# A change to a kernel

A Trainium2 kernel in raw Bass. Each change is traced through the code before it is run; then its result is given, and at the end why.

## The inputs

From the reference program:

~~~python
kernel_name = 'mk_adaln_d1_jaxref_r8_40161d'
_drawn_inputs = setup_inputs
def setup_inputs(seed: int=0):
    np.random.seed(seed)
    _w = jnp.asarray
    def _L0_attn_setup():
        import jax, jax.numpy as jnp
        import numpy as np
        B, L, E, H = (4, 128, 128, 16)
        D = E // H
        SPARSITY = 0.4
        NEG_INF = jnp.float32(-1e+30)
        key = jax.random.key(seed)
        ks = jax.random.split(key, 8)
        s = 0.02
        return {'hidden_states': jax.random.normal(ks[0], (B, L, E), jnp.float32), 'qkv_w': jax.random.normal(ks[1], (3 * E, E), jnp.float32) * s, 'qkv_b': jax.random.normal(ks[2], (3 * E,), jnp.float32) * s, 'r_w1': jax.random.normal(ks[3], (E // 4, E), jnp.float32) * s, 'r_b1': jax.random.normal(ks[4], (E // 4,), jnp.float32) * s, 'r_w2': jax.random.normal(ks[5], (H, E // 4), jnp.float32) * s, 'r_b2': jax.random.normal(ks[6], (H,), jnp.float32) * s}
    _L0_attn_in = _L0_attn_setup()
    def _L0_ffn_setup():
        import jax, jax.numpy as jnp
        import numpy as np
        B, T, D, E = (4, 128, 128, 8)
        HD = 4 * D
        key = jax.random.key(seed)
        k1, k2, k3, k4 = jax.random.split(key, 4)
        std = 0.5 * D ** (-0.5)
        bound = 3.0 ** 0.5 * std
        x = jax.random.normal(k1, (B, T, D), dtype=jnp.float32)
        router_w = jax.random.normal(k2, (E, D), dtype=jnp.float32) * 0.02
        expert_fc = jax.random.uniform(k3, (E, D, HD), dtype=jnp.float32, minval=-bound, maxval=bound)
        expert_proj = jax.random.normal(k4, (E, D, HD), dtype=jnp.float32) * 0.02
        return {'x': x, 'router_w': router_w, 'expert_fc': expert_fc, 'expert_proj': expert_proj}
    _L0_ffn_in = _L0_ffn_setup()
    _L0_c = _w((lambda *s: np.random.randn(*s).astype(np.float32) * 0.05)(1, 128))
    _L0_wmod = _w((lambda *s: np.random.randn(*s).astype(np.float32) * 0.05)(128, 6 * 128) * 128 ** (-0.5))
    _d = {'L0_attn_hidden_states': _L0_attn_in['hidden_states'], 'L0_attn_qkv_w': _L0_attn_in['qkv_w'], 'L0_attn_qkv_b': _L0_attn_in['qkv_b'], 'L0_attn_r_w1': _L0_attn_in['r_w1'], 'L0_attn_r_b1': _L0_attn_in['r_b1'], 'L0_attn_r_w2': _L0_attn_in['r_w2'], 'L0_attn_r_b2': _L0_attn_in['r_b2'], 'L0_ffn_router_w': _L0_ffn_in['router_w'], 'L0_ffn_expert_fc': _L0_ffn_in['expert_fc'], 'L0_ffn_expert_proj': _L0_ffn_in['expert_proj'], 'L0_c': _L0_c, 'L0_wmod': _L0_wmod}
    _x0 = _d['L0_attn_hidden_states']
    _d['L0_attn_hidden_states'] = jax.random.normal(jax.random.fold_in(jax.random.key(seed), 1), (1, 2048, 128), dtype=_x0.dtype)
    del _x0
    return _d
def setup_inputs(seed=0):
    import zlib
    import numpy as np
    out = dict(_drawn_inputs(seed))
    spreads = {}
    factors = {'L0_attn_qkv_w': 8.0,
     'L0_attn_qkv_b': 8.0,
     'L0_attn_r_w1': 8.0,
     'L0_attn_r_b1': 8.0,
     'L0_attn_r_w2': 8.0}
    for name, (base, spread) in spreads.items():
        noise = np.random.default_rng([zlib.crc32(name.encode()), seed]).standard_normal(out[name].shape)
        drawn = base * np.exp(spread * noise) if base else spread * noise
        out[name] = jnp.asarray(drawn.astype(out[name].dtype))
    for name, factor in factors.items():
        out[name] = (out[name] * factor).astype(out[name].dtype)
    return out
~~~

## The kernel

This version passes the check below. Parts that the changes do not touch are left out, as marked.

~~~python
import itertools
from contextlib import ExitStack
import concourse.bass as bass
from concourse import mybir
P = 128
F32 = mybir.dt.float32
BF16 = mybir.dt.bfloat16
FP16 = mybir.dt.float16
I32 = mybir.dt.int32
U32 = mybir.dt.uint32
ALU = mybir.AluOpType
ACT = mybir.ActivationFunctionType
AX = mybir.AxisListType
L = 2048
E = 128
H = 16
D = E // H
KEEP = int(L * 0.4)
NT = L // P
NP = H // 2
# ... lines 21 to 25 left out
STEPS = 13
# ... lines 27 to 33 left out
ROWS = 32
GROUPS = P // ROWS
CODES = GROUPS * BLOCKS
# ... lines 37 to 42 left out
RING = 3
# ... lines 44 to 66 left out
                ring.append(("unit", LEAD + UPC * n + j))
    return ring
RING_USE = ring_table()
# ... lines 70 to 76 stand in the diff
def constants():
    import numpy as np
    p = np.arange(P)
    cols = {}
    cols["ident"] = np.eye(P)
    cols["same_head"] = (p[:, None] % H == p[None, :] % H)
    cols["before"] = (p[:, None] % H == p[None, :] % H) & (p[:, None] // H < p[None, :] // H)
    cols["place"] = np.broadcast_to(np.arange(ROWS), (P, ROWS))
    u, js = np.arange(NT) // CHUNKS, np.arange(NT) % CHUNKS
# ... lines 86 to 91 left out
    cols["to_row"] = to_row.reshape(P, -1)
    add = np.zeros((P, NP, STEPS))
    for i in range(NP):
        add[:, i, :6] = 2 * i
        add[:, i, 7:] = 2 * i + 1
        add[:, i, 6] = np.where(p < REM, 2 * i, np.where(p >= GAP, 2 * i + 1, 1 << 20))
    cols["row_add"] = add.reshape(P, -1)
    cols["shift"] = (np.where(p % H % 2 == 0, 0, GAP) - 1.0 - NOT_KEPT)[:, None]
# ... lines 100 to 106 stand in the diff
    st = np.zeros((ROUNDS + 1, 4))
    for r in range(ROUNDS):
        st[r] = np.arange(4) * (2.0 ** -4) * 4.0 ** -r
    cols["steps"] = np.broadcast_to(st.reshape(1, -1), (P, 4 * (ROUNDS + 1)))
    at, n = {}, 0
    for k, v in cols.items():
        at[k] = (n, n + v.shape[1])
        n += v.shape[1]
    table = np.concatenate([np.asarray(v, np.float32) for v in cols.values()], axis=1)
    return np.ascontiguousarray(table), at
def build(nc, x, w_q, w_kv, b_q, b_kv, w_r1, b_r1, w_r2, b_r2, c_col, wmod, w_route, w_fc, w_proj, const, out):
    _, at = constants()
# ... lines 119 to 125 stand in the diff
        def ps(name, shape, dt=F32):
            return ctx.enter_context(nc.psum_tensor(name, shape, dt))
        def sem(name):
            return ctx.enter_context(nc.semaphore(name))
# ... lines 130 to 155 left out
        HT = sb("HT", [P, SLOT_TILES * P])
# ... lines 157 to 160 left out
        WE = sb("WE", [P, NE, 2 * HD])
        KV = sb("KV", [P, NT, 2 * E])
# ... lines 163 to 177 left out
        ABUF = sb("ABUF", [P, 2112])
# ... lines 179 to 191 left out
        QS = sb("QS", [P, 2, L], BF16)
# ... lines 193 to 208 left out
        gate = sb("gate", [P, 2, E])
        gsign = sb("gsign", [P, 2, E])
        gabs = sb("gabs", [P, 2, E])
        gneg = sb("gneg", [P, 2, E])
        one_cb = sb("one_cb", [P, 1])
# ... lines 214 to 220 stand in the diff
        OHB = sb("OHB", [P, NE * NT], BF16)
        TOT = sb("TOT", [P, NE, NT])
        CUM = sb("CUM", [P, 1 + NE * NT])
        EN = sb("EN", [P, 6, NE])
        ENI = sb("ENI", [P, 2, NE], I32)
# ... lines 226 to 240 stand in the diff
        RELU = flat[:, 5120:7168].rearrange("p (k c) -> p k c", k=2)
        RL, R2 = RELU[:, 0, :].rearrange("p (a c) -> p a c", a=2), RELU[:, 1, :].rearrange("p (a c) -> p a c", a=2)
        WFC, WPROJ = WB[:, :, 0:HD], WB[:, :, HD:]
        ST = ps("ST", [P, 2, 1024])
        SC = ps("SC", [P, RING, 512])
        OP = ps("OP", [P, 512])
        MP, MI = SC[:, 1, :], SC[:, 2, :]
        def bank(pos):
            return SC[:, pos % RING, :]
# ... lines 250 to 263 left out
        def cc(name):
            a, b = at[name]
            return C[:, a:b]
        ident, same_head, before = cc("ident"), cc("same_head"), cc("before")
# ... lines 268 to 279 left out
        mrow = sem("mrow")
        idx_ready = sem("idx_ready")
# ... lines 282 to 292 stand in the diff
        place_ready = sem("place_ready")
        init_pool = sem("init_pool")
# ... lines 295 to 301 left out
        v_step = sem("v_step")
        rec_ready = sem("rec_ready")
# ... lines 304 to 311 stand in the diff
        stats_ready = sem("stats_ready")
        std_ready = sem("std_ready")
# ... lines 314 to 343 left out
        hst_done = sem("hst_done")
        hst_ready = sem("hst_ready")
# ... lines 346 to 369 left out
        tail_step = sem("tail_step")
        xn2_ready = sem("xn2_ready")
# ... lines 372 to 377 left out
        gathered_early = sem("gathered_early")
        gathered_late = sem("gathered_late")
# ... lines 380 to 386 stand in the diff
            for g in range(4):
                sp.dma_start(X[:, 4 * g:4 * g + 4, :], x_t[:, 4 * g:4 * g + 4, :]).then_inc(x_in[g], 16)
                if g == 1:
                    sp.dma_start(C[:, :], const).then_inc(const_in, 16)
            for dst, src in ((WR1, w_r1), (WR2S, w_r2), (BR1, b_r1), (BR2, b_r2), (WQ, w_q), (WKV, w_kv), (BQ, b_q),
                             (WROUTE, w_route)):
                sp.dma_start(dst[:, :], src).then_inc(w_in, 16)
            sp.dma_start(BG[:, :, :, :], b_kv).then_inc(bias_in, 16)
            for g in range(4):
                sp.wait_ge(kv_ready, 2 * g + 2)
                sp.dma_start(kv_t[:, 4 * g:4 * g + 4, :], KV[:, 4 * g:4 * g + 4, :]).then_inc(kv_out, 16)
            for part in range(PARTS):
                sp.wait_ge(q_ready, 4 * part + 4)
                sp.dma_start(q_parts_dram[:, part, :, :], QP[:, part, :]).then_inc(qparts_out, 16)
            sp.wait_ge(qparts_out, 16 * PARTS)
            sp.wait_ge(qs_zero, 2)
# ... lines 403 to 408 left out
            def m_rows(n):
                c = n % NQ
                sp.wait_ge(mt_ready, n + 1)
# ... lines 412 to 418 left out
            sp.wait_ge(columns_ready, AHEAD)
            for n, w_part in enumerate((w_fc, w_proj)):
                sp.dma_start(WE[:, :, HD * n:HD * (n + 1)], w_part.rearrange("n p c -> p n c"))\
                    .then_inc(we_in, 16)
            for n in range(NCH):
                if n % NQ == 0 and 1 <= n // NQ < NP - 1:
                    sp.wait_ge(st_filled, KSTEPS * n)
# ... lines 426 to 443 stand in the diff
            nc.gpsimd.memset(G[:, :, :, :], 0.0).then_inc(pool_step, 1)
# ... lines 445 to 451 stand in the diff
                    c0 = 32 * j + H * u
                    nc.gpsimd.tensor_copy(WR2[32 * j:32 * j + RH, u, c0:c0 + H], WR2S[32 * j:32 * j + RH, :])\
# ... lines 454 to 456 left out
            holds = cc("holds")
            for b in range(2):
                nc.gpsimd.memset(KS[:, b, 0:12, KROWS:SROWS], 1.0).then_inc(pool_step, 1)
                pool.wait_ge(pool_step, next_step())
                nc.gpsimd.tensor_copy(KS[:, b, 12, KROWS:SROWS], holds.to_broadcast([P, PARTS])).then_inc(pool_step, 1)
# ... lines 462 to 470 left out
            nc.gpsimd.tensor_copy(place16[:, :, :], cc("place").rearrange("p (q a) -> p q a", a=1)
                                  .to_broadcast([P, ROWS, NT])).then_inc(place_ready, 1)
# ... lines 473 to 476 left out
            def gathers(i, tiles=range(STEPS), fetched=gathered):
# ... lines 478 to 481 left out
                for s in tiles:
                    if i >= 2:
                        pool.wait_ge(exp_done, KSTEPS * GATHER_FROM[i] + 2 * s + 1)
                    pool.indirect_dma_start(
                        G[:, i % 2, slot_of(s), :], None, kv_dram,
                        bass.IndirectOffsetOnAxis(ap=idx[:, i, s:s + 1].bitcast(U32), axis=0),
                        bounds_check=L * H - 1, oob_is_err=False).then_inc(fetched, 16)
            def prep(i):
# ... lines 490 to 497 left out
                nc.gpsimd.tensor_tensor(G[:, b, :, :], G[:, b, :, :], BG[:, i, :, :], ALU.add).then_inc(k_step, 1)
# ... lines 499 to 545 left out
            def columns(i):
# ... lines 547 to 551 left out
                shape = [P, NT * 2, CODES]
# ... lines 553 to 557 left out
                nc.gpsimd.tensor_scalar(by_code_of, by_code_of, 0.0, None, ALU.is_equal).then_inc(columns_late, 1)
                pool.wait_ge(columns_late, done + 2)
                nc.gpsimd.tensor_tensor(by_tile, by_tile, token.rearrange("p (t c) -> p t c", c=1)
                                        .to_broadcast([P, NT, 2 * CODES]), ALU.mult).then_inc(columns_late, 1)
# ... lines 562 to 585 left out
            pool.wait_ge(gate_ready, 1)
            pool.wait_ge(o_norm, 2 * (NP - 1))
            for g in range(4):
# ... lines 589 to 607 stand in the diff
            act.dma_start(WMOD[:, :], wmod).then_inc(mod_in, 16)
            act.wait_ge(mod_in, 32)
            nc.scalar.activation(csig[:, :], ccol[:, :], ACT.Sigmoid).then_inc(silu_ready, 1)
            for g in range(4):
                act.wait_ge(stats_ready, 8 * g + 8)
# ... lines 613 to 622 stand in the diff
                nc.scalar.activation(HT[:, 512 * g:512 * g + 512], ST[:, g // 2, 512 * (g % 2):512 * (g % 2) + 512],
                                     ACT.Identity, bias=mod_col[:, 0:1], scale=one_ca[:, 0:1])\
                    .then_inc(ht_ready, 1)
            act.wait_ge(w_in, 16 * 8)
            act.wait_ge(h1_done, 1)
            nc.scalar.activation(H1[:, :], SC[:, 0, :], ACT.Relu, bias=BR1[:, 0:1]).then_inc(h1_ready, 1)
            act.wait_ge(logit_done, 1)
            nc.scalar.activation(logit_sigmoid[:, :], SC[:, 1, 0:CT], ACT.Sigmoid, bias=BR2[:, 0:1]).then_inc(score0, 1)
# ... lines 631 to 649 left out
            def copy_rows(i):
# ... lines 651 to 653 left out
                nc.scalar.activation(rows16[:, :], tokens_of(i)[1], ACT.Copy, scale=float(H)).then_inc(rows_copied, 1)
# ... lines 655 to 680 left out
            def weights(n, k, weighed):
# ... lines 682 to 684 left out
                cols = 512 if k == 3 else 1024
                nc.scalar.activation(PR[:, k, 0:cols], ST[:, (KSTEPS * n + k) % 2, 0:cols], ACT.Exp,
                                     scale=float(D) ** -0.5).then_inc(exp_done, 1)
# ... lines 688 to 712 left out
            def turned2(g):
                act.wait_ge(xt2_done, g + 1)
                nc.scalar.activation(H2T[:, 512 * g:512 * g + 512], ST[:, g // 2, 512 * (g % 2):512 * (g % 2) + 512],
# ... lines 716 to 720 left out
                                     bias=eps[:, 0:1]).then_inc(std2_ready, 1)
                if g:
                    turned2(g - 1)
# ... lines 724 to 747 stand in the diff
            next_step = itertools.count(1).__next__
            v.memset(ones[:, :], 1.0).then_inc(dve_step, 1)
            dve.wait_ge(dve_step, next_step())
            v.memset(eps[:, :], EPS).then_inc(dve_step, 1)
            dve.wait_ge(dve_step, next_step())
            for r in (32, 96):
                v.memset(QS[r:r + 32, :, :].bitcast(F32), 0.0).then_inc(qs_zero, 1)
# ... lines 755 to 761 left out
            def normalize1(g):
# ... lines 763 to 765 left out
                for t in range(4 * g, 4 * g + 4):
                    v.tensor_scalar(XN[:, t, :], X[:, t, :], mv[:, t, 0:1], rstd[:, t:t + 1], ALU.subtract,
                                    ALU.mult).then_inc(xn_ready, 1)
# ... lines 769 to 771 left out
            v.tensor_tensor(silu[:, :], ccol[:, :], csig[:, :], ALU.mult).then_inc(dve_step, 1)
            dve.wait_ge(dve_step, next_step())
            v.tensor_scalar(silu_b[:, :], ones[:, :], silu[:, 0:1], None, ALU.mult).then_inc(silu_ready, 1)
# ... lines 775 to 782 left out
            v.tensor_scalar(one_ca[:, :], mod_col[:, 1:2], 1.0, None, ALU.add).then_inc(mod_ready, 1)
            normalize1(3)
            v.tensor_scalar(one_cb[:, :], mod_col[:, 4:5], 1.0, None, ALU.add).then_inc(dve_step, 1)
# ... lines 786 to 788 left out
            v.tensor_scalar(gsign[:, :, :].rearrange(g2), g_ps, 0.0, 2.0, ALU.is_ge, ALU.mult).then_inc(dve_step, 1)
            dve.wait_ge(dve_step, next_step())
            v.tensor_scalar(gneg[:, :, :].rearrange(g2), g_ps, -1.0, 0.25, ALU.mult, ALU.max).then_inc(dve_step, 1)
# ... lines 792 to 799 left out
            v.memset(TEI[:, SLOT_TILES:], 0).then_inc(dve_step, 1)
# ... lines 801 to 804 left out
            v.tensor_copy(lowerb[:, :], cc("lower")).then_inc(dve_step, 1)
# ... lines 806 to 808 left out
            v.tensor_scalar(minusb[:, :], ident, -1.0, None, ALU.mult).then_inc(init_dve, 1)
            v.tensor_copy(identb[:, :], ident).then_inc(init_dve, 1)
# ... lines 811 to 813 left out
            v.tensor_scalar(candidate[:, 0, :], steps[:, 0:4], 0.5, None, ALU.add).then_inc(dve_step, 1)
            dve.wait_ge(dve_step, next_step())
            for r in range(ROUNDS):
# ... lines 817 to 819 left out
                if r + 1 <= ROUNDS:
                    v.tensor_scalar(next_from[:, r, :], steps[:, 4 * (r + 1):4 * (r + 2)], candidate[:, r, 0:1], None,
                                    ALU.add).then_inc(dve_step, 1)
# ... lines 823 to 827 left out
                v.scalar_tensor_tensor(candidate[:, r + 1, :], reached[:, r:r + 1].to_broadcast([P, 4]),
                                       2.0 ** -4 * 4.0 ** -r, next_from[:, r, :], ALU.mult, ALU.add).then_inc(dve_step, 1)
                dve.wait_ge(dve_step, next_step())
            T = candidate[:, ROUNDS, 0:1]
# ... lines 832 to 874 left out
            def columns(i):
                shape = [P, NT * 2, CODES]
# ... lines 877 to 881 left out
                v.tensor_tensor(B1[:, i].rearrange("p t e c -> p t (e c)"), B0[:, i].rearrange("p t e c -> p t (e c)"),
                                token.rearrange("p (t c) -> p t c", c=1).to_broadcast([P, NT, 2 * CODES]),
                                ALU.mult).then_inc(columns_ready, 1)
            def onehot(i):
                if i >= 2:
                    dve.wait_ge(idx_mm, i - 1)
                shape = [P, 2, ROWS, NT]
                v.tensor_tensor(A1[:, i % 2, :, :, :], place16[:, :, :].rearrange("p q (a t) -> p a q t", a=1).to_broadcast(shape),
                                lo_of[:, 2 * i:2 * i + 2, :].rearrange("p e (q t) -> p e q t", q=1).to_broadcast(shape),
                                ALU.is_equal).then_inc(onehot_ready, 1)
            def index(i):
                dve.wait_ge(row_mm, i + 1)
                v.scalar_tensor_tensor(idx[:, i, :], tokens_of(i)[1], float(H),
                                       row_add[:, STEPS * i:STEPS * (i + 1)], ALU.mult, ALU.add).then_inc(idx_ready, 1)
# ... lines 896 to 903 left out
            def prep(tiles, count, landed, first, done):
# ... lines 905 to 910 left out
                v.tensor_tensor(G[:, 0, tiles, :], G[:, 0, tiles, :], BG[:, 0, tiles, :], ALU.add).then_inc(k_first, 1)
# ... lines 912 to 928 left out
            v.tensor_copy(KT[0:64, 0, :], SC[0:64, 1, :].bitcast(BF16)[:, 0:KTCOLS]).then_inc(kt_even, 1)
# ... lines 930 to 975 left out
            early_heads, last_heads = slice(0, E - 2 * D), slice(E - 2 * D, E)
            dve.wait_ge(gated, 4)
# ... lines 978 to 985 stand in the diff
                v.reciprocal(REC[:, 1, ts, :], OTS[:, 1, ts, D::16]).then_inc(tail_step, 1)
                dve.wait_ge(tail_step, next_tail())
                for e in range(2):
                    c0 = E - 2 * D + D * e
                    v.tensor_tensor(AT[:, ts, c0:c0 + D], OTS[:, 1, ts, 16 * e:16 * e + D],
                                    REC[:, 1, ts, e:e + 1].to_broadcast([P, 4, D]), ALU.mult).then_inc(tail_step, 1)
                    last = next_tail()
                dve.wait_ge(tail_step, last)
                v.tensor_tensor(GAT[:, ts, last_heads], AT[:, ts, last_heads],
                                gate[:, 0:1, last_heads].to_broadcast([P, 4, 2 * D]), ALU.mult).then_inc(tail_step, 1)
                dve.wait_ge(tail_step, next_tail())
                v.tensor_tensor(X2[:, ts, last_heads], GAT[:, ts, last_heads], X[:, ts, last_heads], ALU.add)\
                    .then_inc(x2_ready, 1)
            def statistics2(g):
                dve.wait_ge(x2_ready, 2 + g)
                for t in range(4 * g, 4 * g + 4):
                    v.bn_stats(stats[:, t, :], X2[:, t, :]).then_inc(stats2_ready, 1)
# ... lines 1003 to 1005 left out
            def normalize2(g):
                dve.wait_ge(std2_ready, g + 1)
                v.reciprocal(rstd[:, 4 * g:4 * g + 4], std[:, 4 * g:4 * g + 4]).then_inc(tail_step, 1)
                dve.wait_ge(tail_step, next_tail())
                for t in range(4 * g, 4 * g + 4):
                    v.tensor_scalar(XN2[:, t, 0:E], X2[:, t, :], mv[:, t, 0:1], rstd[:, t:t + 1], ALU.subtract,
                                    ALU.mult).then_inc(xn2_ready, 1)
# ... lines 1013 to 1027 left out
            v.tensor_reduce(LM[:, 1, :], te(LE[:, 1, :]), AX.X, ALU.add).then_inc(tail_step, 1)
            dve.wait_ge(tail_step, next_tail())
            v.reciprocal(LM[:, 2, :], LM[:, 1, :]).then_inc(tail_step, 1)
            dve.wait_ge(tail_step, next_tail())
            v.tensor_tensor(te(LE[:, 2, :]), te(LE[:, 1, :]), bc(LM[:, 2, :]), ALU.mult).then_inc(tail_step, 1)
            dve.wait_ge(tail_step, next_tail())
            v.tensor_reduce(LM[:, 3, :], te(LE[:, 2, :]), AX.X, ALU.max).then_inc(tail_step, 1)
            dve.wait_ge(tail_step, next_tail())
            v.tensor_tensor(te(LE[:, 3, :]), te(LE[:, 2, :]), bc(LM[:, 3, :]), ALU.is_equal).then_inc(tail_step, 1)
            dve.wait_ge(tail_step, next_tail())
            expert = cc("expert").rearrange("p (e t) -> p t e", e=NE)
            v.tensor_tensor(te(LE[:, 4, :]), te(LE[:, 3, :]), expert, ALU.mult).then_inc(tail_step, 1)
            dve.wait_ge(tail_step, next_tail())
            v.tensor_reduce(slotF[:, :], te(LE[:, 4, :]), AX.X, ALU.min).then_inc(tail_step, 1)
            dve.wait_ge(tail_step, next_tail())
            v.tensor_tensor(OH[:, :, :].rearrange("p e t -> p t e"), expert, bc(slotF[:, :]), ALU.is_equal)\
                .then_inc(tail_step, 1)
            dve.wait_ge(tail_step, next_tail())
# ... lines 1046 to 1051 stand in the diff
                                 ALU.mult, ALU.add).then_inc(tail_step, 1)
            dve.wait_ge(tail_step, next_tail())
            ends = CUM[:, NT::NT]
            starts = CUM[:, 0:NE * NT:NT]
            v.tensor_tensor(EN[:, 0, :], ends, starts, ALU.subtract).then_inc(tail_step, 1)
            dve.wait_ge(tail_step, next_tail())
            v.tensor_scalar(EN[:, 1, :], EN[:, 0, :], P - 1.0, None, ALU.add).then_inc(tail_step, 1)
            dve.wait_ge(tail_step, next_tail())
            v.tensor_copy(ENI[:, 0, :], EN[:, 1, :]).then_inc(tail_step, 1)
            dve.wait_ge(tail_step, next_tail())
            v.tensor_single_scalar(ENI[:, 1, :], ENI[:, 0, :], 7, ALU.logical_shift_right).then_inc(tail_step, 1)
            dve.wait_ge(tail_step, next_tail())
            v.tensor_copy(EN[:, 2, :], ENI[:, 1, :]).then_inc(tail_step, 1)
            dve.wait_ge(tail_step, next_tail())
            v.tensor_tensor_scan(EN[:, 3, :], ones[:, 0:NE], EN[:, 2, :], 0.0, ALU.mult, ALU.add)\
                .then_inc(tail_step, 1)
            dve.wait_ge(tail_step, next_tail())
            v.tensor_tensor(EN[:, 4, :], EN[:, 3, :], EN[:, 2, :], ALU.subtract).then_inc(tail_step, 1)
            dve.wait_ge(tail_step, next_tail())
            v.scalar_tensor_tensor(EN[:, 5, :], EN[:, 4, :], float(P), starts, ALU.mult, ALU.subtract)\
                .then_inc(tail_step, 1)
            dve.wait_ge(tail_step, next_tail())
            v.tensor_tensor(SLB[:, :, :].rearrange("p e t -> p (e t)"), CUM[:, 0:NE * NT], RANK, ALU.add)\
                .then_inc(tail_step, 1)
            dve.wait_ge(tail_step, next_tail())
            v.tensor_tensor(SLC[:, :, :], SLB[:, :, :],
                            EN[:, 5, :].rearrange("p (e a) -> p e a", a=1).to_broadcast([P, NE, NT]), ALU.add)\
                .then_inc(tail_step, 1)
            dve.wait_ge(tail_step, next_tail())
            v.tensor_tensor(SLB[:, :, :], SLC[:, :, :], OH[:, :, :], ALU.mult).then_inc(tail_step, 1)
            dve.wait_ge(tail_step, next_tail())
# ... lines 1083 to 1131 stand in the diff
            pe.wait_ge(const_in, 16)
            pe.wait_ge(silu_ready, 2)
            for c in range(6):
                last = mm(OP[:, c:c + 1], WMOD[:, P * c:P * c + P], silu[:, :], start=True, stop=True)
            for a, c in ((0, 2), (1, 5)):
                last = mm(OP[:, P + P * a:2 * P + P * a], silu_b[:, :], WMOD[:, P * c:P * c + P], start=True, stop=True)
# ... lines 1138 to 1152 left out
            mm(SC[:, 1, 0:CT], WR2[:, 1, :], H1[:, CT:2 * CT], start=False, stop=True).then_inc(logit_done, 1)
            pe.wait_ge(gate_ready, 1)
            def kv(n):
                if n >= 2:
                    pe.wait_ge(kv_ready, n - 1)
                to = [OP[:, :], MI][n % 2]
# ... lines 1159 to 1171 left out
            for r in range(ROUNDS):
                pe.wait_ge(search_dve, 3 * (r + 1))
                mm(SC[:, r % 2, 0:3], same_head16[:, :], counts[:, r, :], start=True, stop=True).then_inc(search_pe, 1)
# ... lines 1175 to 1180 left out
            mm(MP[:, 2:4], same_head, totals[:, :], start=True, stop=True).then_inc(pos_done, 1)
# ... lines 1182 to 1217 left out
            def ring(use):
# ... lines 1219 to 1223 left out
                kind, number = RING_USE[pos - RING]
                if kind == "turn":
                    pe.wait_ge(kt_ready, number)
                else:
                    pe.wait_ge(s_reduced, number + 1)
                return bank(pos)
            def score_unit(u):
# ... lines 1231 to 1235 left out
                to = ring(("unit", u))
# ... lines 1237 to 1246 left out
            def turn_k(i):
                to = bank16(RING_AT["turn", i])
# ... lines 1249 to 1375 left out
            for g in range(4):
                for t in range(4 * g, 4 * g + 4):
                    pe.wait_ge(xn2_ready, t + 1)
                    c0 = 512 * (g % 2) + P * (t % 4)
                    last = nc.tensor.transpose(ST[:, g // 2, c0:c0 + P], XN2[:, t, 0:E], ident)
                last.then_inc(xt2_done, 1)
                if g:
                    route(g - 1)
            route(3)
# ... lines 1385 to 1425 stand in the diff
    for e in range(2):
        at_keys[:, :, e:12:2, :] = bias[e::2][None, :, None, :]
# ... lines 1428 to 1430 left out
def kernel(**inputs):
    import numpy as np
# ... lines 1433 to 1438 left out
    arrays = {
# ... lines 1440 to 1445 left out
        "b_r1": np.tile(g["L0_attn_r_b1"], 4).reshape(P, 1),
        "w_r2": np.tile(g["L0_attn_r_w2"].T, (4, 1)),
        "b_r2": np.tile(g["L0_attn_r_b2"], CHUNKS).reshape(P, 1),
# ... lines 1449 to 1463 left out
~~~

## The check

Each version is built for the chip and then run in the instruction-level simulator with its race detector on. The run must end, and the outputs must be finite and agree with the reference within bounds. A version can fail by a data race, a semaphore race, a deadlock, NaN or inf, wrong values, a read of memory that it has not written, or a refusal by the build. The simulator fills memory that was never written with NaN and refuses most reads of bytes that still belong to an earlier tile.

## Change 1, to the kernel above

~~~diff
--- before.py
+++ after.py
@@ -70,7 +70,9 @@
 RING_AT = {use: pos for pos, use in enumerate(RING_USE)}
 NE = 8
 HD = 4 * E
-SLOT_TILES = NT + NE
+SLOT_TILES = NT + NE - 1
+FETCH = 8
+NOBODY = float(1 << 20)
 ROUNDS = 11
 CHUNKS = 8
 CT = L // CHUNKS
@@ -100,7 +102,8 @@
     holds = ((p < REM) | (p >= GAP))
     cols["holds"] = holds[:, None]
     cols["sum_groups"] = (p[:, None] % 32 == np.arange(32)[None, :])
-    cols["number"] = P * np.arange(NT)[None, :] + p[:, None]
+    cols["number"] = P * np.arange(NT)[None, :] + p[:, None] + 1
+    cols["lane"] = np.broadcast_to(np.arange(P), (P, P))
     cols["lower"] = (p[:, None] < p[None, :])
     cols["expert"] = np.broadcast_to(np.repeat(np.arange(NE), NT) - NE, (P, NE * NT))
     cols["slot_tile"] = np.broadcast_to(np.repeat(np.arange(SLOT_TILES), NE), (P, SLOT_TILES * NE))
@@ -119,7 +122,7 @@
     NCONST = const.shape[1]
     q_parts_dram = nc.dram_tensor("q_parts_dram", (H, PARTS, D, L), BF16, kind="Internal").ap()
     kv_dram = nc.dram_tensor("kv_dram", (L * H, 2 * D), F32, kind="Internal").ap()
-    slots_dram = nc.dram_tensor("slots_dram", (SLOT_TILES * P, E + 1), F32, kind="Internal").ap()
+    rows_dram = nc.dram_tensor("rows_dram", (L, 2 * E), F32, kind="Internal").ap()
     with ExitStack() as ctx:
         def sb(name, shape, dt=F32):
             return ctx.enter_context(nc.sbuf_tensor(name, shape, dt))
@@ -214,7 +217,6 @@
         WROUTE = sb("WROUTE", [P, NE])
         lowerb = sb("lowerb", [P, P], BF16)
         onesb = sb("onesb", [P, P], BF16)
-        zeros = sb("zeros", [P, E + 1])
         LM = sb("LM", [P, 4, NT])
         LE = sb("LE", [P, 6, P])
         OH = sb("OH", [P, NE, NT])
@@ -226,15 +228,22 @@
         SLB = sb("SLB", [P, NE, NT])
         SLC = sb("SLC", [P, NE, NT])
         slotF = sb("slotF", [P, NT])
-        slot = sb("slot", [P, NT], I32)
+        slot_int = sb("slot_int", [P, 3, NT], I32)
+        slot16 = sb("slot16", [P, 2, NT], FP16)
+        lane16 = sb("lane16", [P, P], FP16)
+        tile16 = sb("tile16", [P, SLOT_TILES], FP16)
+        number16 = sb("number16", [P, NT], FP16)
+        in_tile = sb("in_tile", [P, 2, NT, SLOT_TILES], FP16)
+        empty = sb("empty", [P, SLOT_TILES])
         owner = sb("owner", [P, SLOT_TILES], I32)
         TE = sb("TE", [P, SLOT_TILES, NE])
         TEF = sb("TEF", [P, SLOT_TILES])
         TEI = sb("TEI", [P, SLOT_TILES + 1], I32)
         X2 = X[:, :, :]
-        XN2 = ABUF[:, 0:NT * (E + 1)].rearrange("p (t e) -> p t e", e=E + 1)
+        XN2 = ABUF[:, 0:NT * E].rearrange("p (t e) -> p t e", e=E)
         GAT = KV[:, :, 0:E]
-        HS = KV[:, :, :].rearrange("p t c -> p (t c)")[:, 0:SLOT_TILES * (E + 1)].rearrange("p (t e) -> p t e", e=E + 1)
+        HS = KV[:, :, :]
+        at_lane = QS[:, 0, :].bitcast(FP16).rearrange("p (t q) -> p t q", q=P)
         H2T = AT[:, :, :].rearrange("p t e -> p (t e)")
         YS = flat[:, 0:SLOT_TILES * P].rearrange("p (t e) -> p t e", e=E)
         WB = flat[:, 3072:5120].rearrange("p (b c) -> p b c", b=2)
@@ -282,11 +291,7 @@
         we_in = sem("we_in")
         st_filled = sem("st_filled")
         x2_ready = sem("x2_ready")
-        out_in = sem("out_in")
-        scattered = sem("scattered")
-        slots_in = sem("slots_in")
         added = sem("added")
-        slots_zero = sem("slots_zero")
         wr2_zero = sem("wr2_zero")
         pool_step = sem("pool_step")
         wr2_in = sem("wr2_in")
@@ -304,8 +309,12 @@
         prepared0 = sem("prepared0")
         gate_ready = sem("gate_ready")
         gated = sem("gated")
-        slot_ready = sem("slot_ready")
         owner_ready = sem("owner_ready")
+        rows_out = sem("rows_out")
+        fetched = sem("fetched")
+        lanes_ready = sem("lanes_ready")
+        owner_done = sem("owner_done")
+        y_gated = sem("y_gated")
         y_ready = sem("y_ready")
         mod_in = sem("mod_in")
         silu_ready = sem("silu_ready")
@@ -380,7 +389,7 @@
         x_in = [sem(f"x_in_{g}") for g in range(4)]
         block = ctx.enter_context(nc.Block())
         x_t = x[0].rearrange("(t p) e -> p t e", p=P)
-        out_t = out[0].rearrange("(t p) e -> p t e", p=P)
+        rows_t = rows_dram.rearrange("(t p) e -> p t e", p=P)
         kv_t = kv_dram.rearrange("(t p h) d -> p t (h d)", p=P, h=H)
         @block.sync
         def _(sp):
@@ -426,18 +435,17 @@
                     load_q(n // NQ + 1)
                 if n + 1 < NCH:
                     m_rows(n + 1)
-            sp.wait_ge(x2_ready, 2 + 3)
-            sp.dma_start(out_t, X2).then_inc(out_in, 16)
-            sp.wait_ge(scattered, 16 * NT)
-            sp.dma_start(HS[:, :, :], slots_dram.rearrange("(t p) e -> p t e", p=P)).then_inc(slots_in, 16)
+            for g in range(4):
+                ts = slice(4 * g, 4 * g + 4)
+                sp.wait_ge(x2_ready, 2 + g)
+                sp.dma_start(rows_t[:, ts, E:2 * E], X2[:, ts, :]).then_inc(rows_out, 16)
+                sp.wait_ge(xn2_ready, 4 * g + 4)
+                sp.dma_start(rows_t[:, ts, 0:E], XN2[:, ts, :]).then_inc(rows_out, 16)
             sp.wait_ge(added, 16 * SLOT_TILES)
-            sp.wait_ge(slots_zero, 16)
         @block.gpsimd
         def _(pool):
             next_step = itertools.count(1).__next__
             nc.gpsimd.memset(WR2[:, :, :], 0.0).then_inc(wr2_zero, 1)
-            nc.gpsimd.memset(zeros[:, 0:E], 0.0).then_inc(wr2_zero, 1)
-            nc.gpsimd.memset(zeros[:, E:E + 1], float(1 << 20)).then_inc(wr2_zero, 1)
             nc.gpsimd.memset(KS[:, :, :, :], 0.0).then_inc(pool_step, 1)
             nc.gpsimd.memset(VS[:, :, :, :], 0.0).then_inc(pool_step, 1)
             nc.gpsimd.memset(RS[:, :, :], 0.0).then_inc(pool_step, 1)
@@ -445,7 +453,7 @@
             for n in range(4):
                 last_step = next_step()
             pool.wait_ge(pool_step, last_step)
-            pool.wait_ge(wr2_zero, 3)
+            pool.wait_ge(wr2_zero, 1)
             pool.wait_ge(w_in, 16 * 8)
             for j in range(4):
                 for u in range(2):
@@ -589,19 +597,24 @@
                 nc.gpsimd.tensor_tensor(GAT[:, 4 * g:4 * g + 4, 0:E - 2 * D], AT[:, 4 * g:4 * g + 4, 0:E - 2 * D],
                                         gate[:, 0:1, 0:E - 2 * D].to_broadcast([P, 4, E - 2 * D]), ALU.mult)\
                     .then_inc(gated, 1)
-            pool.wait_ge(slot_ready, 1)
-            pool.wait_ge(slots_zero, 16)
-            for t in range(NT):
+            pool.wait_ge(owner_ready, 1)
+            pool.wait_ge(rows_out, 16 * 8)
+            def fetch(n):
+                if n >= NT:
+                    pool.wait_ge(y_ready, n - NT + 1)
                 pool.indirect_dma_start(
-                    slots_dram, bass.IndirectOffsetOnAxis(ap=slot[:, t:t + 1].bitcast(U32), axis=0), XN2[:, t, :], None,
-                    bounds_check=SLOT_TILES * P - 1, oob_is_err=False).then_inc(scattered, 16)
-            pool.wait_ge(owner_ready, 1)
-            pool.wait_ge(out_in, 16)
+                    HS[:, n % NT, :], None, rows_dram,
+                    bass.IndirectOffsetOnAxis(ap=owner[:, n:n + 1].bitcast(U32), axis=0),
+                    bounds_check=L - 1, oob_is_err=False).then_inc(fetched, 16)
+            for n in range(FETCH):
+                fetch(n)
             for n in range(SLOT_TILES):
                 pool.wait_ge(y_ready, n + 1)
                 pool.indirect_dma_start(
                     out[0], bass.IndirectOffsetOnAxis(ap=owner[:, n:n + 1].bitcast(U32), axis=0), YS[:, n, :], None,
-                    bounds_check=L - 1, oob_is_err=False, compute_op=ALU.add).then_inc(added, 16)
+                    bounds_check=L - 1, oob_is_err=False).then_inc(added, 16)
+                if n + FETCH < SLOT_TILES:
+                    fetch(n + FETCH)
         @block.scalar
         def _(act):
             act.dma_start(ccol[:, :], c_col).then_inc(mod_in, 16)
@@ -613,10 +626,6 @@
                 nc.scalar.activation(std[:, 4 * g:4 * g + 4], mv[:, 4 * g:4 * g + 4, 1], ACT.Sqrt,
                                      bias=eps[:, 0:1]).then_inc(std_ready, 1)
             nc.scalar.activation(warmed[:, 0:1], ccol[:, :], ACT.Sigmoid).then_inc(warm, 1)
-            act.wait_ge(wr2_zero, 3)
-            act.dma_start(slots_dram.rearrange("(t p) e -> p t e", p=P),
-                          zeros[:, :].rearrange("p (a e) -> p a e", a=1).to_broadcast([P, SLOT_TILES, E + 1]))\
-               .then_inc(slots_zero, 16)
             act.wait_ge(mod_ready, 2)
             for g in range(4):
                 act.wait_ge(xt_done, g + 1)
@@ -724,24 +733,25 @@
             turned2(3)
             act.wait_ge(tail_dve, 2)
             nc.scalar.activation(LE[:, 1, :], LE[:, 0, :], ACT.Exp).then_inc(exp2_done, 1)
-            for q in range((SLOT_TILES + 3) // 4):
-                n = min(4, SLOT_TILES - 4 * q)
-                act.wait_ge(hst_done, q + 1)
-                nc.scalar.activation(HT[:, 512 * q:512 * q + P * n], ST[:, q % 2, 0:P * n],
+            def turned_rows(n):
+                act.wait_ge(hst_done, n + 1)
+                nc.scalar.activation(HT[:, P * n:P * n + P], ST[:, n % 2, 512:512 + P],
                                      ACT.Identity, bias=mod_col[:, 3:4], scale=one_cb[:, 0:1])\
                     .then_inc(hst_ready, 1)
-            def squared_relu(n, b):
+            def squared_relu(n):
+                b = n % 2
                 act.wait_ge(up_done, n + 1)
-                if not isinstance(n, int) or n >= 2:
+                if n >= 2:
                     act.wait_ge(down_done, n - 1)
                 nc.scalar.activation(RL[:, b, :], SC[:, b, :], ACT.Relu).then_inc(relu_done, 1)
                 act.wait_ge(relu_done, n + 1)
                 nc.scalar.activation(R2[:, b, :], RL[:, b, :], ACT.Square).then_inc(sq_done, 1)
-            squared_relu(0, 0)
-            squared_relu(1, 1)
-            with act.Fori(2, SLOT_TILES - 1, 2) as n:
-                squared_relu(n, 0)
-                squared_relu(n + 1, 1)
+            turned_rows(0)
+            turned_rows(1)
+            for n in range(SLOT_TILES):
+                squared_relu(n)
+                if n + 2 < SLOT_TILES:
+                    turned_rows(n + 2)
         @block.vector
         def _(dve):
             v = nc.vector
@@ -978,8 +988,9 @@
             v.tensor_tensor(X2[:, :, early_heads], GAT[:, :, early_heads], X[:, :, early_heads], ALU.add)\
                 .then_inc(x2_ready, 1)
             next_tail = itertools.count(1).__next__
-            v.tensor_copy(XN2[:, :, E:E + 1], cc("number").rearrange("p (t a) -> p t a", a=1)).then_inc(tail_step, 1)
-            dve.wait_ge(tail_step, next_tail())
+            for to, name in ((lane16, "lane"), (number16, "number"), (tile16, "code")):
+                v.tensor_copy(to[:, :], cc(name)[:, 0:to.shape[1]]).then_inc(tail_step, 1)
+                dve.wait_ge(tail_step, next_tail())
             def last_pair(g):
                 ts = slice(4 * g, 4 * g + 4)
                 dve.wait_ge(ot_ready, NCH - NQ + g + 1)
@@ -1046,6 +1057,7 @@
             v.tensor_copy(OHB[:, :], OH[:, :, :].rearrange("p e t -> p (e t)")).then_inc(oh_ready, 1)
             dve.wait_ge(rank_done, 1)
             RANK = OP[:, 0:P]
+            OWNER = SC[:, 2, 0:SLOT_TILES]
             v.tensor_copy(TOT[:, :, :].rearrange("p e t -> p (e t)"), OP[:, P:2 * P]).then_inc(tail_step, 1)
             dve.wait_ge(tail_step, next_tail())
             v.tensor_tensor_scan(CUM[:, 1:], ones[:, 0:NE * NT], TOT[:, :, :].rearrange("p e t -> p (e t)"), 0.0,
@@ -1083,49 +1095,70 @@
             v.tensor_reduce(slotF[:, :], SLB[:, :, :].rearrange("p e t -> p t e"), AX.X, ALU.add)\
                 .then_inc(tail_step, 1)
             dve.wait_ge(tail_step, next_tail())
-            v.tensor_copy(slot[:, :], slotF[:, :]).then_inc(slot_ready, 1)
+            v.tensor_copy(slot_int[:, 0, :], slotF[:, :]).then_inc(tail_step, 1)
+            dve.wait_ge(tail_step, next_tail())
+            v.tensor_single_scalar(slot_int[:, 1, :], slot_int[:, 0, :], P - 1, ALU.bitwise_and).then_inc(tail_step, 1)
+            dve.wait_ge(tail_step, next_tail())
+            v.tensor_single_scalar(slot_int[:, 2, :], slot_int[:, 0, :], 7, ALU.logical_shift_right).then_inc(tail_step, 1)
+            dve.wait_ge(tail_step, next_tail())
+            v.tensor_copy(slot16[:, :, :], slot_int[:, 1:3, :]).then_inc(tail_step, 1)
+            dve.wait_ge(tail_step, next_tail())
+            v.tensor_tensor(in_tile[:, 0, :, :], tile16[:, :].rearrange("p (a s) -> p a s", a=1)
+                            .to_broadcast([P, NT, SLOT_TILES]),
+                            slot16[:, 1, :].rearrange("p (t a) -> p t a", a=1).to_broadcast([P, NT, SLOT_TILES]),
+                            ALU.is_equal).then_inc(tail_step, 1)
+            dve.wait_ge(tail_step, next_tail())
+            v.tensor_tensor(in_tile[:, 1, :, :], in_tile[:, 0, :, :],
+                            number16[:, :].rearrange("p (t a) -> p t a", a=1).to_broadcast([P, NT, SLOT_TILES]),
+                            ALU.mult).then_inc(lanes_ready, 1)
+            for half in range(2):
+                ts = slice(8 * half, 8 * half + 8)
+                v.tensor_tensor(at_lane[:, ts, :], lane16[:, :].rearrange("p (a q) -> p a q", a=1)
+                                .to_broadcast([P, 8, P]),
+                                slot16[:, 0, ts].rearrange("p (t a) -> p t a", a=1).to_broadcast([P, 8, P]),
+                                ALU.is_equal).then_inc(lanes_ready, 1)
             v.tensor_tensor(TE[:, :, :], cc("slot_tile").rearrange("p (s e) -> p s e", e=NE),
                             EN[:, 3:4, :].to_broadcast([P, SLOT_TILES, NE]), ALU.is_ge).then_inc(tail_step, 1)
             dve.wait_ge(tail_step, next_tail())
             v.tensor_reduce(TEF[:, :], TE[:, :, :], AX.X, ALU.add).then_inc(tail_step, 1)
             dve.wait_ge(tail_step, next_tail())
             v.tensor_scalar(TEI[:, 0:SLOT_TILES], TEF[:, :], NE - 1.0, None, ALU.min).then_inc(tile_ready, 1)
+            dve.wait_ge(owner_done, 1)
+            v.tensor_scalar(empty[:, :], OWNER, 0.0, NOBODY, ALU.is_equal, ALU.mult).then_inc(tail_step, 1)
+            dve.wait_ge(tail_step, next_tail())
+            v.scalar_tensor_tensor(owner[:, :], OWNER, -1.0, empty[:, :], ALU.add, ALU.add).then_inc(owner_ready, 1)
             dve.wait_ge(tile_ready, 1)
             dve.wait_ge(we_in, 32)
-            dve.wait_ge(slots_in, 16)
-            v.tensor_copy(owner[:, :], HS[:, :, E:E + 1].rearrange("p t a -> p (t a)")).then_inc(owner_ready, 1)
             expert_reg = [dve.alloc_register("expert_even"), dve.alloc_register("expert_odd")]
-            def load_expert(n, b):
-                dve.reg_load(expert_reg[b], TEI[0:1, bass.ds(n, 1)])
-            def take_fc(n, b, e):
-                if not isinstance(n, int):
+            def load_expert(n):
+                dve.reg_load(expert_reg[n % 2], TEI[0:1, n:n + 1])
+            def take_fc(n, e):
+                if n >= 2:
                     dve.wait_ge(up_done, n - 1)
-                v.tensor_copy(WFC[:, b, :], WE[:, bass.ds(e, 1), 0:HD].rearrange("p a c -> p (a c)"))\
+                v.tensor_copy(WFC[:, n % 2, :], WE[:, bass.ds(e, 1), 0:HD].rearrange("p a c -> p (a c)"))\
                     .then_inc(fc_ready, 1)
-            def take_proj(n, b, e):
-                if not isinstance(n, int):
+            def take_proj(n, e):
+                if n >= 2:
                     dve.wait_ge(down_done, n - 1)
-                v.tensor_copy(WPROJ[:, b, :], WE[:, bass.ds(e, 1), HD:].rearrange("p a c -> p (a c)"))\
+                v.tensor_copy(WPROJ[:, n % 2, :], WE[:, bass.ds(e, 1), HD:].rearrange("p a c -> p (a c)"))\
                     .then_inc(proj_ready, 1)
-            def gated_result(n, b):
+            def result(n):
                 dve.wait_ge(down_done, n + 1)
-                v.tensor_tensor(YS[:, bass.ds(n, 1), :].rearrange("p a e -> p (a e)"), ST[:, b, 0:E], gate[:, 1, :],
-                                ALU.mult).then_inc(y_ready, 1)
-            load_expert(0, 0)
-            for n in range(2):
-                e = dve.snap(expert_reg[n], min_val=0, max_val=NE - 1)
-                take_fc(n, n, e)
-                load_expert(n + 1, 1 - n)
-                take_proj(n, n, e)
-            with dve.Fori(2, SLOT_TILES - 1, 2) as n:
-                for b in range(2):
-                    e = dve.snap(expert_reg[b], min_val=0, max_val=NE - 1)
-                    take_fc(n + b, b, e)
-                    load_expert(n + b + 1, 1 - b)
-                    take_proj(n + b, b, e)
-                    gated_result(n + b - 2, b)
+                v.tensor_tensor(YS[:, n, :], ST[:, n % 2, 0:E], gate[:, 1, :], ALU.mult).then_inc(y_gated, 1)
+                dve.wait_ge(y_gated, n + 1)
+                dve.wait_ge(fetched, 16 * (n + 1))
+                v.tensor_tensor(YS[:, n, :], YS[:, n, :], HS[:, n % NT, E:2 * E], ALU.add).then_inc(y_ready, 1)
+            load_expert(0)
+            for n in range(SLOT_TILES):
+                e = dve.snap(expert_reg[n % 2], min_val=0, max_val=NE - 1)
+                take_fc(n, e)
+                if n + 1 < SLOT_TILES:
+                    load_expert(n + 1)
+                take_proj(n, e)
+                if n >= 2:
+                    result(n - 2)
             for n in range(SLOT_TILES - 2, SLOT_TILES):
-                gated_result(n, n % 2)
+                result(n)
         @block.tensor
         def _(pe):
             mm = nc.tensor.matmul
@@ -1385,41 +1418,44 @@
             pe.wait_ge(oh_ready, 1)
             mm(OP[:, 0:P], lowerb[:, :], OHB[:, :], start=True, stop=True)
             mm(OP[:, P:2 * P], onesb[:, :], OHB[:, :], start=True, stop=True).then_inc(rank_done, 1)
-            pe.wait_ge(slots_in, 16)
-            for q in range((SLOT_TILES + 3) // 4):
-                if q >= 2:
-                    pe.wait_ge(hst_ready, q - 1)
-                for t in range(4 * q, min(4 * q + 4, SLOT_TILES)):
-                    c0 = P * (t % 4)
-                    last = nc.tensor.transpose(ST[:, q % 2, c0:c0 + P], HS[:, t, 0:E], ident)
-                last.then_inc(hst_done, 1)
-            pe.wait_ge(hst_ready, (SLOT_TILES + 3) // 4)
-            def up(n, b):
+            for t in range(NT):
+                pe.wait_ge(lanes_ready, 2 + t // 8)
+                last = mm(SC[:, 2, 0:SLOT_TILES], at_lane[:, t, :], in_tile[:, 1, t, :], start=(t == 0), stop=(t == NT - 1))
+            last.then_inc(owner_done, 1)
+            def turn_rows(n):
+                pe.wait_ge(fetched, 16 * (n + 1))
+                if n >= 2:
+                    pe.wait_ge(hst_ready, n - 1)
+                nc.tensor.transpose(ST[:, n % 2, 512:512 + P], HS[:, n % NT, 0:E], ident).then_inc(hst_done, 1)
+            def up(n):
+                b = n % 2
                 pe.wait_ge(fc_ready, n + 1)
-                if not isinstance(n, int) or n >= 2:
+                pe.wait_ge(hst_ready, n + 1)
+                if n >= 2:
                     pe.wait_ge(relu_done, n - 1)
                 for c in range(4):
-                    last = mm(SC[:, b, P * c:P * c + P], WFC[:, b, P * c:P * c + P], HT[:, bass.ds(n * P, P)],
+                    last = mm(SC[:, b, P * c:P * c + P], WFC[:, b, P * c:P * c + P], HT[:, P * n:P * n + P],
                               start=True, stop=True)
                 last.then_inc(up_done, 1)
-            def down(n, b):
+            def down(n):
+                b = n % 2
                 pe.wait_ge(proj_ready, n + 1)
                 pe.wait_ge(sq_done, n + 1)
-                if not isinstance(n, int) or n >= 2:
-                    pe.wait_ge(y_ready, n - 1)
+                if n >= 2:
+                    pe.wait_ge(y_gated, n - 1)
                 for c in range(4):
                     last = mm(ST[:, b, 0:E], R2[:, b, P * c:P * c + P], WPROJ[:, b, P * c:P * c + P],
                               start=(c == 0), stop=(c == 3))
                 last.then_inc(down_done, 1)
-            up(0, 0)
-            up(1, 1)
-            down(0, 0)
-            with pe.Fori(2, SLOT_TILES - 1, 2) as n:
-                up(n, 0)
-                down(n - 1, 1)
-                up(n + 1, 1)
-                down(n, 0)
-            down(SLOT_TILES - 1, 1)
+            turn_rows(0)
+            turn_rows(1)
+            up(0)
+            for n in range(SLOT_TILES):
+                if n + 1 < SLOT_TILES:
+                    up(n + 1)
+                if n + 2 < SLOT_TILES:
+                    turn_rows(n + 2)
+                down(n)
 def laid_out(bias):
     import numpy as np
     at_keys = np.zeros((P, NP, STEPS, 2 * D), np.float32)
~~~

### Trace

1. The hunks in order.
 - `SLOT_TILES` goes from 24 to 23; `FETCH`=8 and `NOBODY`=2^20 are added.
 - Constants: `number` gains 1, `lane` is added, and `slot_tile` shrinks with `SLOT_TILES`.
 - DRAM: `slots_dram` becomes `rows_dram` (2048 x 256 fp32).
 - SBUF: `zeros` and `slot` go; `slot_int`, `slot16`, `lane16`, `tile16`, `number16`, `in_tile` and `empty` come. `XN2` has pitch 128, `HS` is all of `KV` (16 slots), and `at_lane` aliases `QS[:, 0]`.
 - Semaphores: `out_in`, `scattered`, `slots_in`, `slots_zero` and `slot_ready` go; `rows_out`, `fetched`, `lanes_ready`, `owner_done` and `y_gated` come.
 - SP: eight stores to `rows_dram` replace the store to `out` and the `HS` load.
 - Pool: `wr2_zero` waits for 1; gathers run 8 ahead and plain scatters replace accumulating ones.
 - ACT: the zero fill is gone, `turned_rows` is per tile, and the loop is unrolled.
 - DVE: owner arithmetic, an unrolled expert loop, and an added residual.
 - PE: an owner matmul into `SC[:, 2, 0:23]`, per-tile transposes into `ST[:, b, 512:640]`, and an unrolled loop.

2. Are 23 tiles enough? Eight experts with 2048 tokens need at most floor((2048 + 8*127)/128) = floor(23.94) = 23 tiles. They are enough. `YS` takes 23*128 = 2944 columns of `flat`, below `WB` at 3072.

3. Owner arithmetic. `number` runs from 1 to 2048, and every integer up to 2048 is exact in fp16. Lane and tile come from `slot_int` by `bitwise_and` 127 and a shift by 7. The matmul sums over p and t, giving `OWNER[q, s]` = token + 1, or 0 for an empty slot. Then `OWNER - 1 + empty` gives the token, or 2^20 - 1, which `bounds_check=L - 1` drops. The `scalar_tensor_tensor` has one PSUM input (`OWNER`) and one SBUF input, which is legal. `tile16` copies `cc("code")[:, 0:23]`; the line that defines `code` is left out, so its values cannot be checked.

4. `lanes_ready`: `in_tile` makes 1, half 0 makes 2, half 1 makes 3. PE waits for `2 + t // 8`: 2 for t=0..7 and 3 for t=8..15. DVE is a strict FIFO and the only incrementer, so each count names one instruction. The `in_tile` multiply follows a `tail_step` wait on its first plane. This closes.

5. The start of `HS`. `GAT` shares `KV[:, :, 0:E]`; could a gather overwrite `GAT` while DVE reads it? SP stores group g after `x2_ready, 2 + g`, and Pool waits for `rows_out, 16 * 8`, the total of all eight stores. Every `GAT` read precedes that. Because 128 is the total, sharing `rows_out` is harmless. Empty slots keep old finite `KV` data, and those rows are never scattered.

6. Reuse of `HS` slots. `fetch(16)` waits for `y_ready, 1`. That increment is `result(0)`'s final add, which reads `HS[:, 0, E:2E]`. It comes after `down_done` 1, so after `up(0)`, after `hst_ready` 1, and after the transpose that read `HS[:, 0, 0:E]`. Both readers are finished. The last, `fetch(22)`, waits for `y_ready, 7`, which covers slot 6 in the same way.

7. Does each gather land before its readers? Pool issues `fetch(0)` to `fetch(7)` with no wait between them; each does `.then_inc(fetched, 16)` on the one semaphore. PE's `turn_rows(0)` does `pe.wait_ge(fetched, 16 * (n + 1))`, that is 16, and then reads `HS[:, 0, 0:E]`.
 - At that point up to eight gathers, worth 128 increments, may be in flight.
 - The Trainium skill's DMA page says a DMA's 16 increments come from SDMA engines finishing independently. A wait of this form can pass before DMA k has landed, because later DMAs' early completions fill the count. It asks for one semaphore per in-flight slot.
 - Example: 15 engines complete tile 0, the sixteenth lags, and one of the fifteen completes its share of tile 1. `fetched` is 16 while part of tile 0 is missing.

8. Does another line order it? PE's only other waits before that transpose concern earlier work; none mentions a gather's completion. The one Pool queue does not help, since nothing orders DMAs across the engines.
 - `turn_rows(1)` waits for 32 with up to eight issued, the same case.
 - Middle trip: `turn_rows(8)` waits for 144. `fetch(8)` follows `y_ready, 1`, which itself rests on the same partial count (`fetched` 16 in `result(0)`), so it proves nothing about gathers 1 to 7. Gathers 9 and later can be in flight as well.
 - Last trip: `turn_rows(22)` waits for 368 = 16*23, the total, so that wait is unambiguous.
 - DVE's `dve.wait_ge(fetched, 16 * (n + 1))` in `result` has the same defect for `HS[:, n % NT, E:2 * E]`.

 Increments of different gathers can therefore meet one wait.

9. The surrounding code, for comparison: the `X` loads use one semaphore per group, `x_in[g]`; `w_in` (16*8), `qparts_out`, `we_in` (32) and `added` (16*23) are waited for at their totals. `fetched` departs from that pattern.

10. Deadlock in the tail loop? PE runs turn 0, turn 1, up 0, up 1, turn 2, down 0, up 2, turn 3, down 1. ACT runs turned 0, turned 1, squared 0, turned 2, squared 1, turned 3. `down(0)` needs `sq_done` 1, which precedes `turned_rows(2)`. `up(2)` needs `hst_ready` 3 and `fc_ready` 3, and DVE's `take_fc(2)` needs only `up_done` 1. At n=14 `turn_rows(16)` needs `fetch(16)`, issued after `y_ready` 9, which comes from `down(8)`. No cycle appears.

11. PSUM and operand reuse. `down` writes `ST[:, b, 0:128]` and the transpose `ST[:, b, 512:640]`, 2 KiB apart and so in different banks. `turn_rows(n)` waits for `hst_ready, n - 1`. `down(n)` waits for `y_gated, n - 1`, which follows the read of `ST` two tiles back. `WFC` is guarded by `up_done, n - 1`; `WPROJ` and `R2` by `down_done, n - 1`. `OWNER` sits in `SC` bank 2, apart from `up`'s banks 0 and 1.

12. Removed pieces. `zeros` made two of the three `wr2_zero` increments; the remaining memset makes 1 and Pool waits for 1. The store of `X2` to `out` is replaced by the residual add, and each of the 2048 rows is scattered exactly once, so dropping accumulation is sound.

13. Weighing. The arithmetic, slot reuse, banks and loop order hold on the printed lines. The one fault found is the partial wait on `fetched`, reached first at `turn_rows(0)` and present on nearly every trip. A data race on `HS` is its consequence, but the immediate defect is a wait that increments of different in-flight gathers can satisfy. The forecast is a semaphore race.

Verdict before the run: it fails with a semaphore race (chance of passing: 14 in 100).

### Result

The version failed with a semaphore race.

~~~text
SemaphoreRace: PE (I-8176) waits for semaphore $136 fetched >= 16, which can be met by Pool (I-995) (incremented it to 16) and also by Pool (I-1016) (incremented it to 128): on hardware the wait may pass after either.
~~~

## Trying a fix

Steps 7 and 8 found it: PE's `fetched >= 16` in `turn_rows(0)` can be met by Pool I-995 or by I-1016, which brought the count to 128. The repair must give each gather in flight its own semaphore, for PE's wait and DVE's alike.

~~~diff
--- before.py
+++ after.py
@@ -312,5 +312,5 @@
         owner_ready = sem("owner_ready")
         rows_out = sem("rows_out")
-        fetched = sem("fetched")
+        fetched = [sem(f"fetched_{k}") for k in range(FETCH)]
         lanes_ready = sem("lanes_ready")
         owner_done = sem("owner_done")
@@ -606,5 +606,5 @@
                     HS[:, n % NT, :], None, rows_dram,
                     bass.IndirectOffsetOnAxis(ap=owner[:, n:n + 1].bitcast(U32), axis=0),
-                    bounds_check=L - 1, oob_is_err=False).then_inc(fetched, 16)
+                    bounds_check=L - 1, oob_is_err=False).then_inc(fetched[n % FETCH], 16)
             for n in range(FETCH):
                 fetch(n)
@@ -1147,5 +1147,5 @@
                 v.tensor_tensor(YS[:, n, :], ST[:, n % 2, 0:E], gate[:, 1, :], ALU.mult).then_inc(y_gated, 1)
                 dve.wait_ge(y_gated, n + 1)
-                dve.wait_ge(fetched, 16 * (n + 1))
+                dve.wait_ge(fetched[n % FETCH], 16 * (n // FETCH + 1))
                 v.tensor_tensor(YS[:, n, :], YS[:, n, :], HS[:, n % NT, E:2 * E], ALU.add).then_inc(y_ready, 1)
             load_expert(0)
@@ -1424,5 +1424,5 @@
             last.then_inc(owner_done, 1)
             def turn_rows(n):
-                pe.wait_ge(fetched, 16 * (n + 1))
+                pe.wait_ge(fetched[n % FETCH], 16 * (n // FETCH + 1))
                 if n >= 2:
                     pe.wait_ge(hst_ready, n - 1)
~~~

Gather `n + 8` reuses gather `n`'s semaphore only after Pool's `y_ready, n + 1`, which follows DVE's wait for gather `n`. Its increments are therefore ordered after those that PE and DVE counted. The last counts are 48 for remainders 0 to 6 and 32 for 7. Seven more semaphores are needed; the total is partly left out but likely fits in 256, the core's count, of which some are reserved. A wrong `code` table or a later race could still show, but a pass is likely. Chance of passing: 80 in 100.

The patched version passed the check.

The pass confirms that the retargeted waits and the counts 48 and 32 hold, though the patched version was not run on a chip. The forecast's "likely fits in 256" rested partly on left-out lines; the build accepted the seven added semaphores. The patch cures the fault, keeps up to eight gathers in flight, and costs only those semaphores. The four hunks were tested together, so none is proven alone. The "must" before the run is too strict: a wait for the total of the gathers issued, or a Pool wait for each gather before the next is issued, would also remove the ambiguity.

## Why change 1 failed

The Trainium skill's DMA page wants one semaphore per in-flight slot. Among DMAs in flight on one semaphore, an increment that a wait did not count is safe only if ordered after the wait or after the counted increments; those of the later gathers already in flight were neither. Before the change, one `HS` load had `slots_in` alone, waited for at 16. On a chip, the transpose or residual add could read stale bytes; the page reports stale partitions on trn2.

The trace in hindsight. The verdict was right about the kind of failure. Step 7 decided it, by comparing a wait for one gather with everything in flight on its semaphore, and step 8 carried it to later trips, where 368 = 16 × 23, which `turn_rows(22)` on PE and `result(22)` on DVE both wait for, is the one total.

The patched version keeps the owner arithmetic, the `HS` slot reuse, the PSUM banks and the unrolled loop order unchanged, so its pass shows no further fault there that the check catches, in the simulator and on these inputs. Step 3 left the definition of `code` open; the same pass indicates that its first 23 columns serve.

To carry over. When several DMAs may be in flight on one semaphore, look at each increment that a wait does not count. If it is ordered neither after the wait nor after the counted increments, the wait does not prove that any particular DMA has landed. Give each DMA in flight its own semaphore, wait for the total of all that are issued, or order the later DMA after the wait or after the counted increments.
